# A change to a kernel

A Trainium2 kernel in raw Bass. Each change is traced through the code before it is run; then its result is given, and at the end why.

## The inputs

From the reference program:

~~~python
kernel_name = 'mk_xattn_ffn_d1_seqx_r8_6b2e9e'
~~~

The reference program's inputs, by name, type and shape:

~~~text
x: float32 [32, 128, 128]
ctx_1024: float32 [32, 128, 128]
L0_xattn_Wq: float32 [128, 128]
L0_xattn_bq: float32 [128]
L0_xattn_Wk: float32 [128, 128]
L0_xattn_bk: float32 [128]
L0_xattn_Wv: float32 [128, 128]
L0_xattn_bv: float32 [128]
L0_xattn_Wo: float32 [128, 128]
L0_xattn_bo: float32 [128]
L0_ffn_wqkv: float32 [2, 128, 1536]
L0_ffn_q_scale: float32 [2, 64]
L0_ffn_k_scale: float32 [2, 64]
L0_ffn_wo: float32 [2, 512, 128]
L0_ffn_ln_g: float32 [2, 128]
L0_ffn_ln_b: float32 [2, 128]
L0_ffn_w1: float32 [2, 128, 682]
L0_ffn_b1: float32 [2, 682]
L0_ffn_w2: float32 [2, 341, 128]
L0_ffn_b2: float32 [2, 128]
~~~

## The kernel

This version passes the check below. Parts that the changes do not touch are left out, as marked.

~~~python
from contextlib import ExitStack
import concourse.bass as bass
from concourse import mybir
fp32 = mybir.dt.float32
bf16 = mybir.dt.bfloat16
ALU = mybir.AluOpType
ACT = mybir.ActivationFunctionType
AX = mybir.AxisListType
LEAD = 4
class Signal:
    def __init__(self, sem, per):
        self.sem, self.per = sem, per
def after(signal, g, k=None):
    return (g + LEAD) * signal.per + (signal.per if k is None else k)
def pipeline(eng, step, count, lags):
    head = lags + lags % 2
    for t in range(head):
        step(t, t % 2, lambda lag, t=t: lag <= t)
    with eng.Fori(head // 2, count // 2) as pair:
        step(2 * pair, 0, lambda lag: True)
        step(2 * pair + 1, 1, lambda lag: True)
    for t in range(count, count + lags):
        step(t, t % 2, lambda lag, t=t: t - lag < count)
def build(nc, ins, out):
    x, ctx_in = ins["x"], ins["ctx_1024"]
    NS, T, D = x.shape
    HX, DX = 16, 8
    HL, DL = 8, 64
    LAYERS = ins["L0_ffn_wqkv"].shape[0]
    INNER = HL * DL
    HID = ins["L0_ffn_w2"].shape[1]
    NJ = (HID + 127) // 128
    REST = HID - 128 * (NJ - 1)
    CH = 4
    EPS = 1e-5
    SCALE_X = float(DX) ** -0.5
    SCALE_L = 8.0
    NG, GW, SLOTS = HX // 2, 2 * DX, 6
    KG = SLOTS * GW
    HIGH, MID, LOW = (slice(0, 3), slice(2, 5)), (slice(3, 6, 2), slice(0, 6, 5)), (4, 1)
    X_STAT, X_PROJ, X_ROT, X_SCORE, X_WEIGH, X_Y = range(6)
    L_PROJ, L_ROT, L_SCORE, L_WEIGH = range(4)
    F_STAT, F_NORM, F_UP, F_DOWN = range(4)
    with ExitStack() as ctx:
        def sb(name, shape, dt=fp32):
            return ctx.enter_context(nc.sbuf_tensor(name, shape, dt))
        def signal(name, per=1):
            return Signal(ctx.enter_context(nc.semaphore(name)), per)
        x_all = sb("x_all", [128, NS, D])
        y_all = sb("y_all", [128, NS, D])
        ident = sb("ident", [128, 128])
        identb = sb("identb", [128, 128], bf16)
        shiftm = sb("shiftm", [128, 128])
        bandm = sb("bandm", [128, CH * 128], bf16)
# ... lines 55 to 58 left out
        gmask = sb("gmask", [128, 2])
        selin = sb("selin", [3 * HX, HX])
        sel = sb("sel", [3 * HX, HX, 128], bf16)
        nhalf = sb("nhalf", [128, 2 * HL])
        wx_in = sb("wx_in", [128, 4, D])
# ... lines 64 to 96 left out
        topp = sb("topp", [128, 3, HX], bf16)
        topr = sb("topr", [128, HX])
        topT = sb("topT", [3 * HX, 128], bf16)
# ... lines 100 to 110 left out
        ps = ctx.enter_context(nc.psum_tensor("ps", [128, 8, 512], fp32))
        S = lambda n: ctx.enter_context(nc.semaphore(n))
# ... lines 113 to 119 left out
        x_bias, x_v = signal("x_bias"), signal("x_v")
# ... lines 121 to 124 left out
        x_topp, x_topt, x_toptc = signal("x_topp", 4), signal("x_topt"), signal("x_toptc")
        x_st, x_exp, x_pv = (signal(n, HX // CH) for n in ("x_st", "x_exp", "x_pv"))
        x_rsum, x_o, x_ot, x_otc, x_wo, x_res = (signal(n) for n in ("x_rsum", "x_o", "x_ot", "x_otc", "x_wo", "x_res"))
# ... lines 128 to 141 left out
        def begin(eng, *signals):
            for s in signals:
                eng.sem_inc(s.sem, LEAD * s.per)
        def rows(j):
            return 128 if j < NJ - 1 else REST
        def bc(ap, shape):
            return ap.to_broadcast(shape)
        def settle(eng):
            eng.sem_inc(settled, 1)
# ... lines 151 to 154 left out
        N_CONST = len(consts) + 4
        N_WL, N_WF_IN = 2 + 6, 4 + 2 * NJ + 2
        N_SETUP = 8
        @block.sync
        def _(eng):
# ... lines 160 to 167 left out
            def load(t, p):
                eng.dma_start(x_all[:, bass.ds(t, 1), :], x[bass.ds(t, 1), :, :].rearrange("s t d -> t s d"))\
                   .then_inc(x_in[p], 16)
                eng.dma_start(ctxb[:, p:p + 1, :], ctx_in[bass.ds(t, 1), :, :].rearrange("s t d -> t s d"))\
                   .then_inc(ctx_in_sem[p], 16)
# ... lines 173 to 185 left out
                def of(name):
                    return ins["L0_ffn_" + name][bass.ds(layer, 1)]
# ... lines 188 to 225 left out
            OUT_CHUNKS = 4
# ... lines 227 to 233 left out
        def _(eng):
# ... lines 235 to 243 left out
            def step_x(t, p, active):
                def project_in():
                    g, b = t - X_PROJ, (p - X_PROJ) % 2
                    eng.wait_ge(x_norm.sem, after(x_norm, g))
                    eng.wait_ge(ctx_in_sem[b], 8 * (g - b + 2))
                    eng.wait_ge(x_trc.sem, after(x_trc, g - 1))
                    eng.wait_ge(x_v.sem, after(x_v, g - 2))
                    eng.wait_ge(x_bias.sem, after(x_bias, g - 1))
                    eng.transpose(ps[:, 1, 0:128], xn[:, b, :], ident[:, :])
                    eng.transpose(ps[:, 1, 128:256], ctxb[:, b, :], ident[:, :]).then_inc(x_tr.sem, 1)
                def project_qk():
                    g, b = t - X_PROJ, (p - X_PROJ) % 2
                    eng.wait_ge(x_trc.sem, after(x_trc, g))
                    eng.matmul(ps[:, 1, 256:384], hT[:, b, 0, :], wx[:, 0, :], start=True, stop=True)
                    eng.matmul(ps[:, 1, 384:512], hT[:, b, 1, :], wx[:, 1, :], start=True, stop=True)\
                       .then_inc(x_proj.sem, 1)
                def project_v():
                    g, b = t - X_ROT, (p - X_ROT) % 2
                    eng.wait_ge(x_v.sem, after(x_v, g - 1))
                    eng.wait_ge(x_bias.sem, after(x_bias, g))
                    if active(X_PROJ):
                        eng.wait_ge(x_trc.sem, after(x_trc, g + 1))
                    eng.matmul(ps[:, 1, 0:128], hT[:, b, 1, :], wx[:, 2, :], start=True, stop=True)\
                       .then_inc(x_vproj.sem, 1)
                def parts_T(i):
                    g, b = t - X_SCORE, (p - X_SCORE) % 2
                    eng.wait_ge(x_lo.sem, after(x_lo, g))
                    eng.wait_ge(x_qkc.sem, after(x_qkc, g - 1, i + 3))
                    for n in range(4):
                        mm = eng.matmul(ps[0:KG, 2 + i % 2, n * 128:(n + 1) * 128],
                                        parts[:, b, i // 2, (i % 2) * 4 + n, :, :].rearrange("p s d -> p (s d)"),
                                        identb[:, :], start=True, stop=True)
                    mm.then_inc(x_qkt.sem, 1)
                def scores(c):
                    g, b = t - X_SCORE, (p - X_SCORE) % 2
                    eng.wait_ge(x_qkc.sem, after(x_qkc, g, 3 + c // 2))
                    eng.wait_ge(x_max.sem, after(x_max, g - 1, c + 3))
                    for n in range(2):
                        mm = eng.matmul(ps[:, 4 + c % 2, n * 256:(n + 1) * 256], qx[:, b, 2 * c + n, :],
                                        kx[:, b, 2 * c + n, :, :].rearrange("p a b -> p (a b)"), start=True, stop=True)
                    mm.then_inc(x_s.sem, 1)
                def maxima_T():
                    g = t - X_WEIGH
                    eng.wait_ge(x_topp.sem, after(x_topp, g))
                    eng.wait_ge(x_res.sem, after(x_res, g - 1))
                    eng.matmul(ps[0:3 * HX, 7, 256:384], topp[:, :, :].rearrange("p s h -> p (s h)"), identb[:, :],
                               start=True, stop=True).then_inc(x_topt.sem, 1)
                def scores_T(c):
                    g, b = t - X_WEIGH, (p - X_WEIGH) % 2
                    if c == 0:
                        eng.wait_ge(x_toptc.sem, after(x_toptc, g))
                    eng.wait_ge(x_exp.sem, after(x_exp, g - 1, c + 3))
                    for h in range(c * CH, (c + 1) * CH):
                        dst = ps[:, 6 * (1 - c % 2), (h % CH) * 128:(h % CH + 1) * 128]
                        eng.matmul(dst, sel[:, h, :], topT[:, :], start=True, stop=False)
                        mm = eng.matmul(dst, kx[:, b, h // 2, h % 2, :], qx[:, b, h // 2, :], start=False, stop=True)
                    mm.then_inc(x_st.sem, 1)
                def weigh(c):
                    g, b = t - X_WEIGH, (p - X_WEIGH) % 2
                    eng.wait_ge(x_exp.sem, after(x_exp, g, c + 1))
                    if c == 0:
                        eng.wait_ge(x_v.sem, after(x_v, g))
                    for h in range(c * CH, (c + 1) * CH):
                        mm = eng.matmul(ps[:, 7, h * (DX + 1):(h + 1) * (DX + 1)], probT[:, h, :],
                                        vx[:, b, h, :], start=True, stop=True)
                    mm.then_inc(x_pv.sem, 1)
                def o_T():
                    g = t - X_WEIGH
                    eng.wait_ge(x_o.sem, after(x_o, g))
                    eng.transpose(ps[:, 7, 256:384], o_sb[:, 0:128], ident[:, :]).then_inc(x_ot.sem, 1)
                def project_out():
                    g = t - X_WEIGH
                    eng.wait_ge(x_otc.sem, after(x_otc, g))
                    eng.matmul(ps[:, 7, 384:512], oT[:, 0:128], wx[:, 3, :], start=True, stop=True)\
                       .then_inc(x_wo.sem, 1)
                if active(X_SCORE):
                    parts_T(0)
                    parts_T(1)
                if active(X_PROJ):
                    project_in()
                if active(X_WEIGH):
                    maxima_T()
                if active(X_SCORE):
                    parts_T(2)
                if active(X_WEIGH):
                    scores_T(0)
                if active(X_SCORE):
                    parts_T(3)
                if active(X_WEIGH):
                    scores_T(1)
                    weigh(0)
                if active(X_SCORE):
                    scores(0)
                if active(X_WEIGH):
                    scores_T(2)
                    weigh(1)
                if active(X_SCORE):
                    scores(1)
                if active(X_WEIGH):
                    scores_T(3)
                    weigh(2)
                if active(X_SCORE):
                    scores(2)
                if active(X_WEIGH):
                    weigh(3)
                if active(X_SCORE):
                    scores(3)
                if active(X_ROT):
                    project_v()
                if active(X_PROJ):
                    project_qk()
                if active(X_WEIGH):
                    o_T()
                    project_out()
            pipeline(eng, step_x, NS, X_Y)
            with eng.Fori(0, LAYERS) as layer:
                base = layer * NS
                def step_l(t, p, active):
                    def tokens_T():
                        g, b = base + t - L_PROJ, (p - L_PROJ) % 2
                        eng.wait_ge(l_yb.sem, after(l_yb, g))
                        eng.wait_ge(l_htc.sem, after(l_htc, g - 1))
                        eng.transpose(ps[:, 0, 0:128], yb[:, b, :], ident[:, :]).then_inc(l_ht.sem, 1)
                    def project_qk():
                        g, b = base + t - L_PROJ, (p - L_PROJ) % 2
                        eng.wait_ge(l_htc.sem, after(l_htc, g))
                        eng.wait_ge(l_sq.sem, after(l_sq, g - 1))
                        for c in range(2):
                            mm = eng.matmul(ps[:, 1 + c, :], hT[:, b, 0, :], wqkv[:, c * INNER:(c + 1) * INNER],
                                            start=True, stop=True)
                        mm.then_inc(l_qk.sem, 1)
                    def project_v():
                        g, b = base + t - L_ROT, (p - L_ROT) % 2
                        eng.wait_ge(l_htc.sem, after(l_htc, g))
                        eng.wait_ge(l_v.sem, after(l_v, g - 1))
                        eng.matmul(ps[:, 3, :], hT[:, b, 0, :], wqkv[:, 2 * INNER:3 * INNER],
                                   start=True, stop=True).then_inc(l_vp.sem, 1)
                    def qk_T():
                        g, b = base + t - L_SCORE, (p - L_SCORE) % 2
                        eng.wait_ge(l_rot.sem, after(l_rot, g))
                        eng.wait_ge(l_sub.sem, after(l_sub, g - 1))
                        for i in range(2 * INNER // 128):
                            mm = eng.transpose(ps[:, 4 + i // 4, (i % 4) * 128:(i % 4 + 1) * 128],
                                               rot[:, b, i * 128:(i + 1) * 128], ident[:, :])
                        mm.then_inc(l_qkt.sem, 1)
                    def scores():
                        g, b = base + t - L_SCORE, (p - L_SCORE) % 2
                        eng.wait_ge(l_qktc.sem, after(l_qktc, g))
                        for c in range(2):
                            eng.matmul(ps[:, 4 + c, :], identb[:, :], bandm[:, :], start=True, stop=True)
                        for h in range(HL):
                            r, c, s = DL * (h % 2), h % 2, h // 2
                            q = qkT[r:r + DL, b, s * 128:(s + 1) * 128]
                            k = qkT[r:r + DL, b, INNER + s * 128:INNER + (s + 1) * 128]
                            mm = eng.matmul(ps[:, 4 + c, s * 128:(s + 1) * 128], q, k,
                                            start=False, stop=True, skip_group_check=True)
                            if s == CH - 1:
                                mm.then_inc(l_s.sem, 1)
# ... lines 402 to 412 left out
                    def weigh(c):
                        g, b = base + t - L_WEIGH, (p - L_WEIGH) % 2
                        eng.wait_ge(l_ptc.sem, after(l_ptc, g, c + 1))
                        if c == 0:
                            eng.wait_ge(l_v.sem, after(l_v, g))
                        for s in range(CH):
                            mm = eng.matmul(ps[:, 6 + c, s * (DL + 1):(s + 1) * (DL + 1)],
                                            probT[:, c * CH + s, :], vl[:, b, 2 * s + c, :], start=True, stop=True)
                        mm.then_inc(l_pv.sem, 1)
                    def o_T():
                        g = base + t - L_WEIGH
                        eng.wait_ge(l_o.sem, after(l_o, g))
                        for i in range(INNER // 128):
                            mm = eng.transpose(ps[:, 6, i * 128:(i + 1) * 128],
                                               o_sb[:, i * 128:(i + 1) * 128], ident[:, :])
                        mm.then_inc(l_ot.sem, 1)
                    def project_out():
                        g = base + t - L_WEIGH
                        eng.wait_ge(l_otc.sem, after(l_otc, g))
                        NB = INNER // 128
                        for i in range(NB):
                            mm = eng.matmul(ps[:, 7, 0:128], oT[:, i * 128:(i + 1) * 128], wol[:, i, :],
                                            start=(i == 0), stop=(i == NB - 1))
                        mm.then_inc(l_wo.sem, 1)
# ... lines 437 to 460 left out
                    def shift():
                        g, b = base + t - F_STAT, (p - F_STAT) % 2
                        eng.wait_ge(f_yb.sem, after(f_yb, g))
                        eng.wait_ge(f_norm.sem, after(f_norm, g - 2))
                        eng.matmul(ps[:, 5 * b, 0:D // 2], shiftm[:, :], yb[:, b, D // 2:D], start=True, stop=True)\
                           .then_inc(f_sh.sem, 1)
                    def tokens_T():
                        g, b = base + t - F_NORM, (p - F_NORM) % 2
                        eng.wait_ge(f_norm.sem, after(f_norm, g))
                        eng.wait_ge(f_tc.sem, after(f_tc, g - 1))
                        eng.transpose(ps[:, 1, 0:128], xn[:, b, :], ident[:, :]).then_inc(f_t.sem, 1)
                    def expand():
                        g, b = base + t - F_UP, (p - F_UP) % 2
                        eng.wait_ge(f_tc.sem, after(f_tc, g))
                        eng.wait_ge(f_hid.sem, after(f_hid, g - 2))
                        for half, bank in ((1, 3 + 4 * b), (0, 2 + 4 * b)):
                            for j in range(NJ):
                                lo = half * HID + 128 * j
                                mm = eng.matmul(ps[0:rows(j), bank, j * 128:(j + 1) * 128],
                                                w1[:, lo:lo + rows(j)], hT[:, b, 0, :], start=True, stop=True)
                            mm.then_inc(f_w1.sem, 1)
                    def contract():
                        g, b = base + t - F_DOWN, (p - F_DOWN) % 2
                        eng.wait_ge(f_hid.sem, after(f_hid, g))
                        eng.wait_ge(y_in.sem, after(y_in, g + NS - 1))
                        for j in range(NJ):
                            k = rows(j) + (j == NJ - 1)
                            mm = eng.matmul(ps[:, 4, 0:128], hid[0:k, b, j, :], w2[0:k, j, :],
                                            start=(j == 0), stop=(j == NJ - 1))
                        mm.then_inc(f_w2.sem, 1)
# ... lines 491 to 501 left out
        def _(eng):
            begin(eng, x_trc, x_hi, x_qkc, x_toptc, x_exp, x_otc, l_htc, l_raw, l_sq, l_v, l_qktc, l_exp, l_ptc, l_otc,
                  f_tc, f_gate)
            eng.wait_ge(setup_t, 1)
            eng.activation(wx[:, :, :].rearrange("p a b -> p (a b)"), ps[:, 0, :], ACT.Copy).then_inc(setup_e, 1)
            def step_x(t, p, active):
                def tokens_T():
                    g, b = t - X_PROJ, (p - X_PROJ) % 2
                    eng.wait_ge(x_tr.sem, after(x_tr, g))
                    eng.wait_ge(x_proj.sem, after(x_proj, g - 2))
                    eng.wait_ge(x_vproj.sem, after(x_vproj, g - 2))
                    eng.activation(hT[:, b, :, :].rearrange("p a b -> p (a b)"), ps[:, 1, 0:256], ACT.Copy)\
                       .then_inc(x_trc.sem, 1)
                def high_parts(i):
                    g, b = t - X_ROT, (p - X_ROT) % 2
                    eng.wait_ge(x_rot.sem, after(x_rot, g))
                    eng.wait_ge(x_qkt.sem, after(x_qkt, g - 2))
                    eng.activation(parts[:, b, i, :, HIGH[i], :],
                                   bc(rot[:, b, i * D:(i + 1) * D].rearrange("p (g d) -> p g d", d=GW).unsqueeze(2),
                                      [128, NG, 3, GW]), ACT.Copy).then_inc(x_hi.sem, 1)
                def parts_T(i):
                    g, b = t - X_SCORE, (p - X_SCORE) % 2
                    eng.wait_ge(x_qkt.sem, after(x_qkt, g, i + 1))
                    eng.wait_ge(x_st.sem, after(x_st, g - 2))
                    n = 4 * (i % 2)
                    src = ps[0:KG, 2 + i % 2, :].rearrange("p (g t) -> p g t", t=128)
                    if i < 2:
                        eng.activation(qx[:, b, n:n + 4, :], src, ACT.Copy).then_inc(x_qkc.sem, 1)
                    else:
                        eng.activation(kx[:, b, n:n + 4, 0, :], src, ACT.Copy, scale=gmask[0:KG, 0:1])
                        eng.activation(kx[:, b, n:n + 4, 1, :], src, ACT.Copy, scale=gmask[0:KG, 1:2])\
                           .then_inc(x_qkc.sem, 1)
                def maxima_T():
                    g = t - X_WEIGH
                    eng.wait_ge(x_topt.sem, after(x_topt, g))
                    eng.wait_ge(x_st.sem, after(x_st, g - 1))
                    eng.activation(topT[:, :], ps[0:3 * HX, 7, 256:384], ACT.Copy).then_inc(x_toptc.sem, 1)
                def exps(c):
                    g = t - X_WEIGH
                    eng.wait_ge(x_st.sem, after(x_st, g, c + 1))
                    eng.wait_ge(x_pv.sem, after(x_pv, g - 1, c + 1))
                    eng.activation(probT[:, c * CH:(c + 1) * CH, :].rearrange("p a b -> p (a b)"),
                                   ps[:, 6 * (1 - c % 2), :], ACT.Exp, scale=SCALE_X).then_inc(x_exp.sem, 1)
                def o_T():
                    g = t - X_WEIGH
                    eng.wait_ge(x_ot.sem, after(x_ot, g))
                    eng.wait_ge(x_wo.sem, after(x_wo, g - 1))
                    eng.activation(oT[:, 0:128], ps[:, 7, 256:384], ACT.Copy).then_inc(x_otc.sem, 1)
                if active(X_SCORE):
                    parts_T(0)
                    parts_T(1)
                if active(X_WEIGH):
                    maxima_T()
                if active(X_PROJ):
                    tokens_T()
                if active(X_SCORE):
                    parts_T(2)
                if active(X_WEIGH):
                    exps(0)
                if active(X_SCORE):
                    parts_T(3)
                if active(X_WEIGH):
                    exps(1)
                if active(X_ROT):
                    high_parts(0)
                    high_parts(1)
                if active(X_WEIGH):
                    exps(2)
                    exps(3)
                    o_T()
            pipeline(eng, step_x, NS, X_Y)
            with eng.Fori(0, LAYERS) as layer:
                base = layer * NS
                def step_l(t, p, active):
                    def tokens_T():
                        g, b = base + t - L_PROJ, (p - L_PROJ) % 2
                        eng.wait_ge(l_ht.sem, after(l_ht, g))
                        eng.wait_ge(l_vp.sem, after(l_vp, g - 2))
                        H = D // 2
                        eng.activation(hT[0:H, b, 0, :], ps[0:H, 0, 0:128], ACT.Copy).then_inc(l_htc.sem, 1)
                        eng.activation(hT[H:D, b, 0, 1:128], ps[H:D, 0, 0:127], ACT.Copy).then_inc(l_htc.sem, 1)
                    def prob_T(c):
                        g = base + t - L_WEIGH
                        eng.wait_ge(l_pt.sem, after(l_pt, g, c + 1))
                        eng.wait_ge(l_pv.sem, after(l_pv, g - 1, c + 1))
                        eng.activation(probT[:, c * CH:(c + 1) * CH, :].rearrange("p a b -> p (a b)"),
                                       ps[:, 6 + c, :], ACT.Copy).then_inc(l_ptc.sem, 1)
                    def raw_qk():
                        g, b = base + t - L_PROJ, (p - L_PROJ) % 2
                        eng.wait_ge(l_qk.sem, after(l_qk, g))
                        eng.wait_ge(l_t1.sem, after(l_t1, g - 2))
                        eng.wait_ge(l_t2.sem, after(l_t2, g - 2))
                        eng.activation(raw[:, b, :, :].rearrange("p a b -> p (a b)"),
                                       ps[:, 1:3, :].rearrange("p a b -> p (a b)"), ACT.Copy).then_inc(l_raw.sem, 1)
                    def square_qk():
                        g = base + t - L_PROJ
                        eng.wait_ge(l_ss.sem, after(l_ss, g - 1))
                        eng.activation(sq[:, :], ps[:, 1:3, :].rearrange("p a b -> p (a b)"), ACT.Square)\
                           .then_inc(l_sq.sem, 1)
                    def value():
                        g, b = base + t - L_ROT, (p - L_ROT) % 2
                        eng.wait_ge(l_vp.sem, after(l_vp, g))
                        eng.wait_ge(l_pv.sem, after(l_pv, g - 2))
                        eng.activation(vl[:, b, :, 0:DL], ps[:, 3, :].rearrange("p (h d) -> p h d", d=DL), ACT.Copy)\
                           .then_inc(l_v.sem, 1)
                    def qk_T():
                        g, b = base + t - L_SCORE, (p - L_SCORE) % 2
                        eng.wait_ge(l_qkt.sem, after(l_qkt, g))
                        eng.wait_ge(l_s.sem, after(l_s, g - 2))
                        eng.activation(qkT[:, b, :], ps[:, 4:6, :].rearrange("p a b -> p (a b)"), ACT.Copy)\
                           .then_inc(l_qktc.sem, 1)
                    def exps(c):
                        g, b = base + t - L_SCORE, (p - L_SCORE) % 2
                        eng.wait_ge(l_sub.sem, after(l_sub, g, c + 1))
                        s = prob[:, b, c * CH:(c + 1) * CH, :].rearrange("p a b -> p (a b)")
                        eng.activation(s, s, ACT.Exp, scale=SCALE_L).then_inc(l_exp.sem, 1)
                    def o_T():
                        g = base + t - L_WEIGH
                        eng.wait_ge(l_ot.sem, after(l_ot, g))
                        eng.wait_ge(l_wo.sem, after(l_wo, g - 1))
                        eng.activation(oT[:, :], ps[:, 6, :], ACT.Copy).then_inc(l_otc.sem, 1)
                    if active(L_SCORE):
                        qk_T()
# ... lines 625 to 643 left out
                    def tokens_T():
                        g, b = base + t - F_NORM, (p - F_NORM) % 2
                        eng.wait_ge(f_t.sem, after(f_t, g))
                        eng.wait_ge(f_w1.sem, after(f_w1, g - 2))
                        eng.activation(hT[:, b, 0, :], ps[:, 1, 0:128], ACT.Identity, scale=lgb[:, 0:1],
                                       bias=lgb[:, 1:2]).then_inc(f_tc.sem, 1)
                    def gates():
                        g, b = base + t - F_UP, (p - F_UP) % 2
                        eng.wait_ge(f_w1.sem, after(f_w1, g, 1))
                        eng.wait_ge(f_hid.sem, after(f_hid, g - 2))
                        for j in range(NJ):
                            eng.activation(gate[0:rows(j), b, j, :], ps[0:rows(j), 3 + 4 * b, j * 128:(j + 1) * 128],
                                           ACT.Gelu, bias=b1[0:rows(j), 1, j:j + 1]).then_inc(f_gate.sem, 1)
# ... lines 657 to 663 left out
        def _(eng):
# ... lines 665 to 672 left out
            eng.wait_ge(const_in, 16 * N_CONST)
            eng.tensor_copy(identb[:, :], ident[:, :]).then_inc(setup_v, 1)
            eng.tensor_copy(sel[:, :, :], bc(selin[:, :].unsqueeze(2), [3 * HX, HX, 128])).then_inc(setup_v, 1)
            eng.tensor_copy(bandm[:, :].rearrange("p (a b) -> p a b", a=CH),
                            bc(sq[:, 0:128].unsqueeze(1), [128, CH, 128])).then_inc(setup_v, 1)
            eng.wait_ge(setup_v, N_SETUP)
            def step_x(t, p, active):
# ... lines 680 to 693 left out
                def normalise():
                    g, b = t - X_PROJ, (p - X_PROJ) % 2
                    eng.wait_ge(x_rstd.sem, after(x_rstd, g))
                    eng.wait_ge(x_tr.sem, after(x_tr, g - 2))
                    eng.tensor_scalar(xn[:, b, :].unsqueeze(1), x_all[:, bass.ds(g, 1), :], mv[:, b, 0:1],
                                      rstd[:, b, :], ALU.subtract, ALU.mult).then_inc(x_norm.sem, 1)
                def bias_qk():
                    g = t - X_PROJ
                    eng.wait_ge(x_proj.sem, after(x_proj, g))
                    eng.wait_ge(x_t.sem, after(x_t, g - 1))
                    eng.tensor_tensor(raw[:, 0, 0, 0:256], ps[:, 1, 256:512], biasx[:, 0:256], ALU.add)\
                       .then_inc(x_bias.sem, 1)
                def bias_v():
                    g, b = t - X_ROT, (p - X_ROT) % 2
                    eng.wait_ge(x_vproj.sem, after(x_vproj, g))
                    eng.wait_ge(x_pv.sem, after(x_pv, g - 2))
                    eng.tensor_tensor(vx[:, b, :, 0:DX], ps[:, 1, 0:128].rearrange("p (h d) -> p h d", d=DX),
                                      biasx[:, 256:384].rearrange("p (h d) -> p h d", d=DX), ALU.add)\
                       .then_inc(x_v.sem, 1)
                def rotate():
                    g, b = t - X_ROT, (p - X_ROT) % 2
                    eng.wait_ge(x_t.sem, after(x_t, g))
                    eng.wait_ge(x_rest.sem, after(x_rest, g - 2))
                    eng.tensor_tensor(rot[:, b, 0:256], t1[:, b, 0, 0:256], t2[:, b, 0, 0:256], ALU.add)\
                       .then_inc(x_rot.sem, 1)
                def remainder():
                    g, b = t - X_ROT, (p - X_ROT) % 2
                    eng.wait_ge(x_hi.sem, after(x_hi, g))
                    eng.wait_ge(x_lo.sem, after(x_lo, g - 1))
                    eng.tensor_tensor(rest[:, :].rearrange("p (a g d) -> p a g d", a=2, d=GW),
                                      rot[:, b, 0:256].rearrange("p (a g d) -> p a g d", a=2, d=GW),
                                      parts[:, b, :, :, 2, :], ALU.subtract).then_inc(x_rest.sem, 1)
                def middle_parts(i):
                    g, b = t - X_ROT, (p - X_ROT) % 2
                    eng.wait_ge(x_rest.sem, after(x_rest, g))
                    eng.tensor_copy(parts[:, b, i, :, MID[i], :],
                                    bc(rest[:, i * D:(i + 1) * D].rearrange("p (g d) -> p g d", d=GW).unsqueeze(2),
                                       [128, NG, 2, GW])).then_inc(x_mid.sem, 1)
                def low_parts(i):
                    g, b = t - X_ROT, (p - X_ROT) % 2
                    eng.wait_ge(x_mid.sem, after(x_mid, g, i + 1))
                    eng.tensor_tensor(parts[:, b, i, :, LOW[i], :],
                                      rest[:, i * D:(i + 1) * D].rearrange("p (g d) -> p g d", d=GW),
                                      parts[:, b, i, :, 5, :], ALU.subtract).then_inc(x_lo.sem, 1)
                def maxima(c):
                    g, b = t - X_SCORE, (p - X_SCORE) % 2
                    eng.wait_ge(x_s.sem, after(x_s, g, c + 1))
                    if c == 0:
                        eng.wait_ge(x_topp.sem, after(x_topp, g - 2))
                    eng.tensor_reduce(top[:, b, c * CH:(c + 1) * CH],
                                      ps[:, 4 + c % 2, :].rearrange("p (h k) -> p h k", k=128), AX.X, ALU.max)\
                       .then_inc(x_max.sem, 1)
                def inv_sums():
                    g = t - X_WEIGH
                    eng.wait_ge(x_pv.sem, after(x_pv, g))
                    o = ps[:, 7, 0:HX * (DX + 1)].rearrange("p (h d) -> p h d", d=DX + 1)
                    eng.reciprocal(rsum[:, :].unsqueeze(2), o[:, :, DX:DX + 1]).then_inc(x_rsum.sem, 1)
                def o_norm():
                    g = t - X_WEIGH
                    o = ps[:, 7, 0:HX * (DX + 1)].rearrange("p (h d) -> p h d", d=DX + 1)
                    eng.wait_ge(x_rsum.sem, after(x_rsum, g))
                    eng.wait_ge(x_ot.sem, after(x_ot, g - 1))
                    eng.tensor_tensor(o_sb[:, 0:128].rearrange("p (h d) -> p h d", d=DX), o[:, :, 0:DX],
                                      bc(rsum[:, :].unsqueeze(2), [128, HX, DX]), ALU.mult).then_inc(x_o.sem, 1)
                def residual():
                    g = t - X_WEIGH
                    eng.wait_ge(x_wo.sem, after(x_wo, g))
                    eng.wait_ge(x_bo.sem, after(x_bo, g))
                    xi = x_all[:, bass.ds(g, 1), :]
                    eng.tensor_tensor(xi, ps[:, 7, 384:512].unsqueeze(1), xi, ALU.add).then_inc(x_res.sem, 1)
                def stats2(k):
                    g, b = t - X_Y, (p - X_Y) % 2
                    if k == 0:
                        eng.wait_ge(x_res.sem, after(x_res, g))
                        settle(eng)
                        eng.bn_stats(st2[:, b, :], x_all[:, bass.ds(g, 1), :]).then_inc(x_stat2.sem, 1)
                    if k == 1:
                        eng.wait_ge(x_stat2.sem, after(x_stat2, g))
                        settle(eng)
                        eng.bn_aggr(mv2[:, b, :], st2[:, b, :]).then_inc(x_mv2.sem, 1)
                    if k == 2:
                        eng.wait_ge(x_mv2.sem, after(x_mv2, g))
                        eng.wait_ge(x_rstd2.sem, after(x_rstd2, g - 2))
                        eng.tensor_scalar(ve2[:, b, :], mv2[:, b, 1:2], EPS, None, ALU.add).then_inc(x_ve2.sem, 1)
                def normalise_y():
                    g, b = t - X_Y, (p - X_Y) % 2
                    eng.wait_ge(x_rstd2.sem, after(x_rstd2, g))
                    eng.tensor_scalar(y_all[:, bass.ds(g, 1), :], x_all[:, bass.ds(g, 1), :],
                                      mv2[:, b, 0:1], rstd2[:, b, :], ALU.subtract, ALU.mult).then_inc(y_in.sem, 1)
                if active(X_PROJ):
                    normalise()
                if active(X_STAT):
                    stats(0)
                if active(X_Y):
                    stats2(0)
                if active(X_STAT):
                    stats(1)
                if active(X_Y):
                    stats2(1)
                if active(X_STAT):
                    stats(2)
                if active(X_Y):
                    stats2(2)
                if active(X_ROT):
                    rotate()
                if active(X_Y):
                    normalise_y()
                if active(X_SCORE):
                    maxima(0)
                if active(X_ROT):
                    remainder()
                    middle_parts(0)
                    middle_parts(1)
                if active(X_SCORE):
                    maxima(1)
                if active(X_ROT):
                    low_parts(0)
                    low_parts(1)
                if active(X_SCORE):
                    maxima(2)
                    maxima(3)
                if active(X_WEIGH):
                    inv_sums()
                if active(X_PROJ):
                    bias_qk()
                if active(X_WEIGH):
                    o_norm()
                if active(X_ROT):
                    bias_v()
                if active(X_WEIGH):
                    residual()
            pipeline(eng, step_x, NS, X_Y)
            with eng.Fori(0, LAYERS) as layer:
                base = layer * NS
                eng.memset(hT[:, :, 0, 0:1], 0.0).then_inc(shift_zero, 1)
                eng.wait_ge(wl_in, (layer + 1) * (16 * N_WL))
                eng.wait_ge(l_t2.sem, after(l_t2, base - 1))
                for i in range(4):
                    eng.tensor_tensor(tab[:, i, :], ropel[:, i, :], scales[:, i, :], ALU.mult).then_inc(tab_ready, 1)
                eng.wait_ge(tab_ready, (layer + 1) * 4)
                def step_l(t, p, active):
                    flat = t1[:, 0, :, :].rearrange("p a b -> p (a b)")
                    def cosines():
                        g, b = base + t - L_ROT, (p - L_ROT) % 2
                        eng.wait_ge(l_raw.sem, after(l_raw, g))
                        eng.wait_ge(l_rot.sem, after(l_rot, g - 1))
                        eng.tensor_tensor(t1[:, 0, :, :].rearrange("p a (h d) -> p a h d", d=DL),
                                          raw[:, b, :, :].rearrange("p a (h d) -> p a h d", d=DL),
                                          bc(tab[:, 0:4:2, :].unsqueeze(2), [128, 2, HL, DL]), ALU.mult)\
                           .then_inc(l_t1.sem, 1)
                    def squares():
                        g, b = base + t - L_ROT, (p - L_ROT) % 2
                        eng.wait_ge(l_sq.sem, after(l_sq, g))
                        eng.wait_ge(l_ssc.sem, after(l_ssc, g - 2))
                        eng.tensor_reduce(ss[:, b, :], sq[:, :].rearrange("p (h d) -> p h d", d=DL), AX.X, ALU.add)\
                           .then_inc(l_ss.sem, 1)
                    def add_sines():
                        g, b = base + t - L_ROT, (p - L_ROT) % 2
                        eng.wait_ge(l_t1.sem, after(l_t1, g))
                        eng.wait_ge(l_t2.sem, after(l_t2, g))
                        eng.tensor_tensor(flat, flat, t2[:, b, :, :].rearrange("p a b -> p (a b)"), ALU.add)\
                           .then_inc(l_add.sem, 1)
                    def unit_norm():
                        g, b = base + t - L_ROT, (p - L_ROT) % 2
                        eng.wait_ge(l_add.sem, after(l_add, g))
                        eng.wait_ge(l_rn.sem, after(l_rn, g))
                        eng.wait_ge(l_qkt.sem, after(l_qkt, g - 2))
                        eng.tensor_tensor(rot[:, b, :].rearrange("p (h d) -> p h d", d=DL),
                                          flat.rearrange("p (h d) -> p h d", d=DL),
                                          bc(rn[:, b, :].unsqueeze(2), [128, 2 * HL, DL]), ALU.mult)\
                           .then_inc(l_rot.sem, 1)
                    def maxima(c):
                        g, b = base + t - L_SCORE, (p - L_SCORE) % 2
                        eng.wait_ge(l_s.sem, after(l_s, g, c + 1))
                        eng.tensor_reduce(top[:, b, c * CH:(c + 1) * CH],
                                          ps[:, 4 + c, :].rearrange("p (h k) -> p h k", k=128), AX.X, ALU.max)\
                           .then_inc(l_max.sem, 1)
                    def subtract(c):
                        g, b = base + t - L_SCORE, (p - L_SCORE) % 2
                        eng.wait_ge(l_max.sem, after(l_max, g, c + 1))
                        eng.wait_ge(l_pt.sem, after(l_pt, g - 2, c + 1))
                        eng.tensor_tensor(prob[:, b, c * CH:(c + 1) * CH, :],
                                          ps[:, 4 + c, :].rearrange("p (h k) -> p h k", k=128),
                                          bc(top[:, b, c * CH:(c + 1) * CH].unsqueeze(2), [128, CH, 128]),
                                          ALU.subtract).then_inc(l_sub.sem, 1)
                    def inv_sums(c):
                        g = base + t - L_WEIGH
                        o = ps[:, 6 + c, 0:CH * (DL + 1)].rearrange("p (h d) -> p h d", d=DL + 1)
                        eng.wait_ge(l_pv.sem, after(l_pv, g, c + 1))
                        eng.reciprocal(rsum[:, c * CH:(c + 1) * CH].unsqueeze(2), o[:, :, DL:DL + 1])\
                           .then_inc(l_rsum.sem, 1)
                    def o_norm(c):
                        g = base + t - L_WEIGH
                        o = ps[:, 6 + c, 0:CH * (DL + 1)].rearrange("p (h d) -> p h d", d=DL + 1)
                        eng.wait_ge(l_rsum.sem, after(l_rsum, g, c + 1))
                        eng.wait_ge(l_ot.sem, after(l_ot, g - 1))
                        eng.tensor_tensor(o_sb[:, :].rearrange("p (s c d) -> p c s d", c=2, d=DL)[:, c, :, :],
                                          o[:, :, 0:DL],
                                          bc(rsum[:, c * CH:(c + 1) * CH].unsqueeze(2), [128, CH, DL]),
                                          ALU.mult).then_inc(l_o.sem, 1)
                    def residual():
                        g = base + t - L_WEIGH
                        yi = y_all[:, bass.ds(t - L_WEIGH, 1), :]
                        eng.wait_ge(l_wo.sem, after(l_wo, g))
                        eng.wait_ge(l_yb.sem, after(l_yb, g))
                        eng.tensor_tensor(yi, ps[:, 7, 0:128].unsqueeze(1), yi, ALU.add).then_inc(y_attn.sem, 1)
# ... lines 900 to 918 left out
                def step_f(t, p, active):
                    H = D // 2
# ... lines 921 to 936 left out
                    def normalise():
                        g, b = base + t - F_NORM, (p - F_NORM) % 2
                        eng.wait_ge(f_rstd.sem, after(f_rstd, g))
                        eng.wait_ge(f_t.sem, after(f_t, g - 2))
                        eng.tensor_scalar(xn[:, b, 0:H], yb[:, b, 0:H], mv[:, b, 0:1], rstd[:, b, :],
                                          ALU.subtract, ALU.mult).then_inc(f_norm.sem, 1)
                        eng.tensor_scalar(xn[:, b, H:D], ps[:, 5 * b, 0:H], mv[:, b, 0:1], rstd[:, b, :],
                                          ALU.subtract, ALU.mult).then_inc(f_norm.sem, 1)
                    def gated(j):
                        g, b = base + t - F_UP, (p - F_UP) % 2
                        if j == 0:
                            eng.wait_ge(f_w1.sem, after(f_w1, g))
                            eng.wait_ge(f_w2.sem, after(f_w2, g - 2))
                        n = rows(j)
                        eng.wait_ge(f_gate.sem, after(f_gate, g, j + 1))
                        eng.scalar_tensor_tensor(hid[0:n, b, j, :], ps[0:n, 2 + 4 * b, j * 128:(j + 1) * 128],
                                                 b1[0:n, 0, j:j + 1], gate[0:n, b, j, :], ALU.add, ALU.mult)\
                           .then_inc(f_hid.sem, 1)
                    def residual():
                        g = base + t - F_DOWN
                        yi = y_all[:, bass.ds(t - F_DOWN, 1), :]
                        eng.wait_ge(f_w2.sem, after(f_w2, g))
                        eng.wait_ge(f_yb.sem, after(f_yb, g))
                        eng.tensor_tensor(yi, ps[:, 4, 0:128].unsqueeze(1), yi, ALU.add).then_inc(y_in.sem, 1)
# ... lines 961 to 981 left out
        def _(eng):
# ... lines 983 to 985 left out
            def step_x(t, p, active):
                def inv_std():
                    g, b = t - X_STAT, (p - X_STAT) % 2
                    eng.wait_ge(x_ve.sem, after(x_ve, g))
                    eng.wait_ge(x_norm.sem, after(x_norm, g - 2))
                    eng.tensor_tensor(rstd[:, b, :], ve[:, b, :], nhalf[:, 0:1], ALU.pow).then_inc(x_rstd.sem, 1)
                def rotary():
                    g, b = t - X_ROT, (p - X_ROT) % 2
                    eng.wait_ge(x_bias.sem, after(x_bias, g))
                    eng.wait_ge(x_rot.sem, after(x_rot, g - 2))
                    r = raw[:, 0, 0, 0:256].rearrange("p (h d) -> p h d", d=DX)
# ... lines 997 to 1004 left out
                def split_maxima():
# ... lines 1006 to 1008 left out
                    settle(eng)
                    eng.tensor_copy(topp[:, 0, :], top[:, b, :]).then_inc(x_topp.sem, 1)
                    eng.wait_ge(x_topp.sem, after(x_topp, g, 1))
                    eng.tensor_tensor(topr[:, :], top[:, b, :], topp[:, 0, :], ALU.subtract).then_inc(x_topp.sem, 1)
                    eng.wait_ge(x_topp.sem, after(x_topp, g, 2))
                    settle(eng)
                    eng.tensor_copy(topp[:, 1, :], topr[:, :]).then_inc(x_topp.sem, 1)
                    eng.wait_ge(x_topp.sem, after(x_topp, g, 3))
                    eng.tensor_tensor(topp[:, 2, :], topr[:, :], topp[:, 1, :], ALU.subtract).then_inc(x_topp.sem, 1)
                def add_bo():
                    g = t - X_ROT
                    xi = x_all[:, bass.ds(g, 1), :]
                    eng.wait_ge(x_norm.sem, after(x_norm, g))
                    eng.tensor_tensor(xi, xi, box[:, :].unsqueeze(1), ALU.add).then_inc(x_bo.sem, 1)
                def inv_std2():
                    g, b = t - X_Y, (p - X_Y) % 2
                    eng.wait_ge(x_ve2.sem, after(x_ve2, g))
                    eng.wait_ge(y_in.sem, after(y_in, g - 2))
                    eng.tensor_tensor(rstd2[:, b, :], ve2[:, b, :], nhalf[:, 0:1], ALU.pow).then_inc(x_rstd2.sem, 1)
# ... lines 1028 to 1040 left out
                    def copy_y():
                        g, b = base + t - L_PROJ, (p - L_PROJ) % 2
                        eng.wait_ge(y_in.sem, after(y_in, g))
                        eng.wait_ge(l_ht.sem, after(l_ht, g - 2))
                        settle(eng)
                        eng.tensor_copy(yb[:, b:b + 1, :], y_all[:, bass.ds(t - L_PROJ, 1), :]).then_inc(l_yb.sem, 1)
# ... lines 1047 to 1057 left out
                    def inv_norm():
                        g, b = base + t - L_ROT, (p - L_ROT) % 2
                        eng.wait_ge(l_ss.sem, after(l_ss, g))
                        settle(eng)
                        eng.tensor_scalar(ssc[:, :], ss[:, b, :], 1e-24, 1.0, ALU.max, ALU.mult).then_inc(l_ssc.sem, 1)
                        eng.wait_ge(l_ssc.sem, after(l_ssc, g))
                        eng.wait_ge(l_rot.sem, after(l_rot, g - 2))
                        eng.tensor_tensor(rn[:, b, :], ssc[:, :], nhalf[:, :], ALU.pow).then_inc(l_rn.sem, 1)
# ... lines 1066 to 1073 left out
                    def copy_y():
                        g, b = base + t - F_STAT, (p - F_STAT) % 2
                        eng.wait_ge(y_attn.sem, after(y_attn, g))
                        eng.wait_ge(f_norm.sem, after(f_norm, g - 2))
                        eng.wait_ge(f_sh.sem, after(f_sh, g - 2))
                        settle(eng)
                        eng.tensor_copy(yb[:, b:b + 1, :], y_all[:, bass.ds(t - F_STAT, 1), :]).then_inc(f_yb.sem, 1)
                    def inv_std():
                        g, b = base + t - F_STAT, (p - F_STAT) % 2
                        eng.wait_ge(f_ve.sem, after(f_ve, g))
                        eng.wait_ge(f_norm.sem, after(f_norm, g - 2))
                        eng.tensor_tensor(rstd[:, b, :], ve[:, b, :], nhalf[:, 0:1], ALU.pow).then_inc(f_rstd.sem, 1)
# ... lines 1086 to 1089 left out
_INS = ["x", "ctx_1024", "L0_xattn_Wq", "L0_xattn_bq", "L0_xattn_Wk", "L0_xattn_bk", "L0_xattn_Wv", "L0_xattn_bv",
        "L0_xattn_Wo", "L0_xattn_bo", "L0_ffn_wqkv", "L0_ffn_q_scale", "L0_ffn_k_scale", "L0_ffn_wo", "L0_ffn_ln_g",
        "L0_ffn_ln_b", "L0_ffn_w1", "L0_ffn_b1", "L0_ffn_w2", "L0_ffn_b2"]
def constants(T, DX, HX, DL):
    import numpy as np
    f = np.float32
# ... lines 1096 to 1120 left out
def kernel(**inputs):
# ... lines 1122 to 1127 left out
    ins = {name: nc.dram_tensor(name + "_dram", a.shape, mybir.dt.from_np(a.dtype), kind="ExternalInput").ap()
           for name, a in arrays.items()}
    out = nc.dram_tensor("out_dram", inputs["x"].shape, fp32, kind="ExternalOutput").ap()
# ... lines 1131 to 1134 left out
~~~

## The check

Each version is built for the chip and then run in the instruction-level simulator with its race detector on. The run must end, and the outputs must be finite and agree with the reference within bounds. A version can fail by a data race, a semaphore race, a deadlock, NaN or inf, wrong values, a read of memory that it has not written, or a refusal by the build. The simulator fills memory that was never written with NaN and refuses most reads of bytes that still belong to an earlier tile.

## Change 1, to the kernel above

~~~diff
--- before.py
+++ after.py
@@ -38,7 +38,7 @@
     NG, GW, SLOTS = HX // 2, 2 * DX, 6
     KG = SLOTS * GW
     HIGH, MID, LOW = (slice(0, 3), slice(2, 5)), (slice(3, 6, 2), slice(0, 6, 5)), (4, 1)
-    X_STAT, X_PROJ, X_ROT, X_SCORE, X_WEIGH, X_Y = range(6)
+    X_STAT, X_PROJ, X_ROT, X_SCORE, X_WEIGH, X_OUT, X_Y = range(7)
     L_PROJ, L_ROT, L_SCORE, L_WEIGH = range(4)
     F_STAT, F_NORM, F_UP, F_DOWN = range(4)
     with ExitStack() as ctx:
@@ -285,8 +285,9 @@
                 def maxima_T():
                     g = t - X_WEIGH
                     eng.wait_ge(x_topp.sem, after(x_topp, g))
-                    eng.wait_ge(x_res.sem, after(x_res, g - 1))
-                    eng.matmul(ps[0:3 * HX, 7, 256:384], topp[:, :, :].rearrange("p s h -> p (s h)"), identb[:, :],
+                    eng.wait_ge(x_v.sem, after(x_v, g + 1))
+                    eng.wait_ge(x_bias.sem, after(x_bias, g + 2))
+                    eng.matmul(ps[0:3 * HX, 1, 256:384], topp[:, :, :].rearrange("p s h -> p (s h)"), identb[:, :],
                                start=True, stop=True).then_inc(x_topt.sem, 1)
                 def scores_T(c):
                     g, b = t - X_WEIGH, (p - X_WEIGH) % 2
@@ -303,26 +304,31 @@
                     eng.wait_ge(x_exp.sem, after(x_exp, g, c + 1))
                     if c == 0:
                         eng.wait_ge(x_v.sem, after(x_v, g))
+                        eng.wait_ge(x_res.sem, after(x_res, g - 1))
                     for h in range(c * CH, (c + 1) * CH):
                         mm = eng.matmul(ps[:, 7, h * (DX + 1):(h + 1) * (DX + 1)], probT[:, h, :],
                                         vx[:, b, h, :], start=True, stop=True)
                     mm.then_inc(x_pv.sem, 1)
                 def o_T():
-                    g = t - X_WEIGH
+                    g = t - X_OUT
                     eng.wait_ge(x_o.sem, after(x_o, g))
                     eng.transpose(ps[:, 7, 256:384], o_sb[:, 0:128], ident[:, :]).then_inc(x_ot.sem, 1)
                 def project_out():
-                    g = t - X_WEIGH
+                    g = t - X_OUT
                     eng.wait_ge(x_otc.sem, after(x_otc, g))
                     eng.matmul(ps[:, 7, 384:512], oT[:, 0:128], wx[:, 3, :], start=True, stop=True)\
                        .then_inc(x_wo.sem, 1)
                 if active(X_SCORE):
                     parts_T(0)
                     parts_T(1)
+                if active(X_OUT):
+                    o_T()
                 if active(X_PROJ):
                     project_in()
                 if active(X_WEIGH):
                     maxima_T()
+                if active(X_OUT):
+                    project_out()
                 if active(X_SCORE):
                     parts_T(2)
                 if active(X_WEIGH):
@@ -339,22 +345,19 @@
                     weigh(1)
                 if active(X_SCORE):
                     scores(1)
-                if active(X_WEIGH):
-                    scores_T(3)
-                    weigh(2)
-                if active(X_SCORE):
-                    scores(2)
-                if active(X_WEIGH):
-                    weigh(3)
-                if active(X_SCORE):
-                    scores(3)
                 if active(X_ROT):
                     project_v()
                 if active(X_PROJ):
                     project_qk()
                 if active(X_WEIGH):
-                    o_T()
-                    project_out()
+                    scores_T(3)
+                    weigh(2)
+                if active(X_SCORE):
+                    scores(2)
+                if active(X_WEIGH):
+                    weigh(3)
+                if active(X_SCORE):
+                    scores(3)
             pipeline(eng, step_x, NS, X_Y)
             with eng.Fori(0, LAYERS) as layer:
                 base = layer * NS
@@ -535,7 +538,7 @@
                     g = t - X_WEIGH
                     eng.wait_ge(x_topt.sem, after(x_topt, g))
                     eng.wait_ge(x_st.sem, after(x_st, g - 1))
-                    eng.activation(topT[:, :], ps[0:3 * HX, 7, 256:384], ACT.Copy).then_inc(x_toptc.sem, 1)
+                    eng.activation(topT[:, :], ps[0:3 * HX, 1, 256:384], ACT.Copy).then_inc(x_toptc.sem, 1)
                 def exps(c):
                     g = t - X_WEIGH
                     eng.wait_ge(x_st.sem, after(x_st, g, c + 1))
@@ -543,13 +546,15 @@
                     eng.activation(probT[:, c * CH:(c + 1) * CH, :].rearrange("p a b -> p (a b)"),
                                    ps[:, 6 * (1 - c % 2), :], ACT.Exp, scale=SCALE_X).then_inc(x_exp.sem, 1)
                 def o_T():
-                    g = t - X_WEIGH
+                    g = t - X_OUT
                     eng.wait_ge(x_ot.sem, after(x_ot, g))
                     eng.wait_ge(x_wo.sem, after(x_wo, g - 1))
                     eng.activation(oT[:, 0:128], ps[:, 7, 256:384], ACT.Copy).then_inc(x_otc.sem, 1)
                 if active(X_SCORE):
                     parts_T(0)
                     parts_T(1)
+                if active(X_OUT):
+                    o_T()
                 if active(X_WEIGH):
                     maxima_T()
                 if active(X_PROJ):
@@ -568,7 +573,6 @@
                 if active(X_WEIGH):
                     exps(2)
                     exps(3)
-                    o_T()
             pipeline(eng, step_x, NS, X_Y)
             with eng.Fori(0, LAYERS) as layer:
                 base = layer * NS
@@ -756,7 +760,7 @@
                     eng.tensor_tensor(o_sb[:, 0:128].rearrange("p (h d) -> p h d", d=DX), o[:, :, 0:DX],
                                       bc(rsum[:, :].unsqueeze(2), [128, HX, DX]), ALU.mult).then_inc(x_o.sem, 1)
                 def residual():
-                    g = t - X_WEIGH
+                    g = t - X_OUT
                     eng.wait_ge(x_wo.sem, after(x_wo, g))
                     eng.wait_ge(x_bo.sem, after(x_bo, g))
                     xi = x_all[:, bass.ds(g, 1), :]
@@ -796,6 +800,8 @@
                     stats2(2)
                 if active(X_ROT):
                     rotate()
+                if active(X_OUT):
+                    residual()
                 if active(X_Y):
                     normalise_y()
                 if active(X_SCORE):
@@ -809,19 +815,17 @@
                 if active(X_ROT):
                     low_parts(0)
                     low_parts(1)
+                if active(X_PROJ):
+                    bias_qk()
+                if active(X_ROT):
+                    bias_v()
                 if active(X_SCORE):
                     maxima(2)
                     maxima(3)
                 if active(X_WEIGH):
                     inv_sums()
-                if active(X_PROJ):
-                    bias_qk()
                 if active(X_WEIGH):
                     o_norm()
-                if active(X_ROT):
-                    bias_v()
-                if active(X_WEIGH):
-                    residual()
             pipeline(eng, step_x, NS, X_Y)
             with eng.Fori(0, LAYERS) as layer:
                 base = layer * NS
~~~

### Trace

1. The hunks, in order.
   - Stage constants: `X_OUT` = 5 is added, `X_Y` moves from 5 to 6.
   - PE `maxima_T`: output moves from bank 7 to bank 1, columns 256:384. The `x_res` wait is replaced by `x_v` at `g + 1` and `x_bias` at `g + 2`.
   - PE `weigh(0)`: gains the `x_res` wait at `g - 1`.
   - PE `o_T` and `project_out`: now `g = t - X_OUT`, both issued early in the step (bank 7, `o_sb`, `oT`).
   - PE `project_v` and `project_qk`: moved before `scores_T(3)` (bank 1).
   - ACT `maxima_T`: reads bank 1. ACT `o_T`: g = t-5, moved ahead of `maxima_T`.
   - DVE `residual`: g = t-5, after `rotate`. `bias_qk` and `bias_v` move ahead of `maxima(2)`.

2. Pipeline shape. `head = lags + lags % 2` was 5+1 = 6 and is now 6+0 = 6, so the Fori range is unchanged. The head runs t = 0..5 and the tail t = NS..NS+5. At t=6, the first looped step, `X_Y` handles g=0; at t=NS+5 it handles NS-1. Parity `(p - X_Y) % 2` becomes (p-6)%2, which matches g = t-6.

3. Bank 7 in a middle step, t=6. PE `o_T` has g=1 and waits `x_o` for 1, given by `o_norm` in DVE step 5 after its reads of bank 7. `inv_sums` precedes it, and `o_norm` waits on its semaphore. ACT `o_T` waits `x_ot`, and PE `project_out` waits `x_otc`. DVE `residual` waits `x_wo`. `weigh(0)`, g=2, waits `after(x_res, g - 1)`, tile 1, which is that residual. Columns 0:272 overlap 256:384 only after that wait. The removed `x_res` wait of `maxima_T` protected bank 7, and its replacement stands before the first bank 7 write of `weigh`.

4. Does `maxima_T` collide in bank 1? At t=6 (g=2) the earlier DVE readers are `bias_v` of tile 3 and `bias_qk` of tile 4, both from step 5. The new waits name tile g+1 = 3 for `x_v` and g+2 = 4 for `x_bias`, so they cover both. `project_in`, issued before it, waits for the same tiles. ACT runs `maxima_T` before `tokens_T`, and `eng.wait_ge(x_topt.sem, after(x_topt, g))` keeps both ACT reads behind the PE write. The operand is 48 partitions of fp32, legal for PE output and ACT read.

5. Can the next bank 1 write overtake an ACT read? `project_v` follows `scores_T(0)`, which waits `x_toptc`, so the maxima have been copied. While `X_PROJ` is active, `project_v` also waits `x_trc` at g+1. At t=NS+1 that wait goes away, but no `tokens_T` runs either. `project_qk` waits `x_trc` again. `bias_v` stands behind `bias_qk` on DVE, whose `x_proj` wait puts the `project_qk` write before both reads. No overlap is found.

6. Does the new DVE order make a cycle? `bias_v` at t=6 (g=4) waits all four `x_pv` increments of tile 2, and `weigh(3)` of tile 2 is in the same PE step. `maxima(2)` now stands behind `bias_v`. Before `weigh(3)`, PE needs `scores(2)`: `after(x_max, g - 1, 5)`, which is the first increment of its own tile, from `maxima(0)`. `maxima(0)` is ahead of `bias_v`. `scores_T(3)` needs `x_exp` count 6 from tile g-1, hence `exps(1)`. `exps(2)` and `exps(3)` stand behind `high_parts`, which needs `rotate`, also ahead of `bias_v`. `scores(3)` needs `maxima(1)`, ahead too. PE reaches `weigh(3)`, so the middle steps do not lock.

7. Does `residual` stall DVE? It waits `x_wo`: PE `project_out` stands behind `project_in` and `maxima_T`. These need `x_norm` (`normalise`, first on DVE), biases of the previous step, and `x_topp`, fed by the previous step's maxima. ACT `o_T` stands only behind `parts_T(0)` and `parts_T(1)`. It advances. `stats2(0)` for t-6 waits the residual of the previous step.

8. The forward waits at the ends of the range. The first `maxima_T` is t=4, g=0: `x_v` tile 1 and `x_bias` tile 2 come from DVE step 3, where both stages are active. At t=NS+1, g=NS-3: `x_bias` tile NS-1, present from DVE step NS.
   At t=NS+2, g=NS-2: `active(X_WEIGH)` is `t - 4 < NS`, true. The line is `eng.wait_ge(x_bias.sem, after(x_bias, g + 2))`, tile NS, value (NS+4)+1 = NS+5.

9. Can `x_bias` reach NS+5? `x_bias` has per = 1. `begin` gives LEAD = 4, and `bias_qk` increments once per tile for tiles 0..NS-1, because its guard in the tail is `t - 1 < NS`. The total is NS+4. The `begin` list holding `x_bias` is left out, but `rotary` waits `after(x_bias, g)` and `project_in` waits g-1, both consistent with four lead increments. The only printed increment is in `bias_qk`. With NS = 8 the supply is 12 and the demand 13. The older forward wait in `project_v` is under `if active(X_PROJ):`; the two new ones carry no such guard. `x_v` has the same defect one step later: t=NS+3, g=NS-1, demand NS+5 against NS+4.

10. What follows the stall. PE stops in front of `maxima_T` for tile NS-2, so `x_topt` does not rise, ACT waits in its `maxima_T`, and DVE waits in `residual` for tile NS-3, since `project_out` is behind the stalled PE wait. No printed line after that point adds to `x_bias`; the layer loops use the `l_` and `f_` signals. The stall is permanent.

11. Left-out places: the rest of `step_x` on GpSimd (`rotary`, the opening waits of `split_maxima`, the call order) and of `stats`. The changed `X_Y` reaches `inv_std2`, whose printed waits use g and g-2 consistently. Nothing there is needed for the finding.

12. Weighing. Bank 1 and bank 7 sharing closes through `x_bias`, `x_v`, `x_toptc`, `x_otc` and `x_res`, so no race is expected ahead of the tail. The unguarded `g + 2` wait is one more than every increment the printed code supplies, on every schedule. The forecast is a deadlock in the cross-attention drain at t = NS+2.

Verdict before the run: it deadlocks (chance of passing: 3 in 100).

### Result

The version deadlocked.

~~~text
DeadlockException: Deadlock detected!
simulate(): machine quiescent with 11 timeline(s) still parked — deadlock:
  The program has branches, so an instruction said to be still to come may never run.
  Core 0: PE is stuck at I-1162 (Matmult, kernel.py:290): x_bias (Sem125) is 36 and must be >= 37. Everything found on this core that adds to it has run; DVE I-3454 (TensorTensor, kernel.py:708) is the last in program order.
  Core 0: ACT is stuck at I-2445 (EventSemaphore, just before kernel.py:541): x_topt (Sem139) is 34 and must be >= 35. PE I-1162 (Matmult, kernel.py:290) would add 1, but PE is stuck at it; 1 more instruction would add to it.
  Core 0: PL is stuck at I-4503 (EventSemaphore, just before kernel.py:1014): x_max (Sem137) is 140 and must be >= 144. DVE I-3528 (TensorReduce, kernel.py:747) would add 1, but comes 4 instructions after I-3522, where DVE is stuck; 3 more instructions would add to it.
  Core 0: DVE is stuck at I-3522 (EventSemaphore, just before kernel.py:767): x_wo (Sem148) is 33 and must be >= 34. PE I-1164 (Matmult, kernel.py:319) would add 1, but comes 1 instruction after I-1162, where PE is stuck; 2 more instructions would add to it.
  Core 0: SP is stuck at I-134 (EventSemaphore): l_qk (Sem158) is 4 and must be >= 36. PE I-1356 (Matmult, kernel.py:375) would add 1, but comes 140 instructions after I-1162, where PE is stuck; 5 more instructions would add to it.
~~~

## Trying a fix

Steps 8 and 9 found this: PE I-1162 in `maxima_T` wants x_bias 37 and holds 36, so NS is 32 and tile 32 does not exist. Each forward wait needs its tile's guard: `X_ROT` for `g + 2`, `X_SCORE` for `x_v` at `g + 1`, short one step later.

~~~diff
--- before.py
+++ after.py
@@ -286,6 +286,8 @@
                     g = t - X_WEIGH
                     eng.wait_ge(x_topp.sem, after(x_topp, g))
-                    eng.wait_ge(x_v.sem, after(x_v, g + 1))
-                    eng.wait_ge(x_bias.sem, after(x_bias, g + 2))
+                    if active(X_SCORE):
+                        eng.wait_ge(x_v.sem, after(x_v, g + 1))
+                    if active(X_ROT):
+                        eng.wait_ge(x_bias.sem, after(x_bias, g + 2))
                     eng.matmul(ps[0:3 * HX, 1, 256:384], topp[:, :, :].rearrange("p s h -> p (s h)"), identb[:, :],
                                start=True, stop=True).then_inc(x_topt.sem, 1)
~~~

Tile g+1 is t-3 and tile g+2 is t-2, so the guards keep exactly the waits whose tiles exist. PE waits for x_bias of tile 31 at t=33 and x_v of tile 31 at t=34; the skipped waits come after these, with no further bias read of bank 1. The largest demand becomes 36, which is supplied. The remaining risk is a second fault in the drain or in the left-out GpSimd code; none shows in printed lines. Chance of passing: 90 in 100.

The patched version passed the check.

The run confirms that the drain completes once both waits are guarded; the patched version was not run on a chip. The patch cures the fault, adds no order and gives up no overlap or part of the change. No run tested the `X_SCORE` guard alone. Reading NS = 32 from 36 assumes four lead increments for `x_bias`, likely in a left-out `begin` list.

## Why change 1 failed

The deciding rule comes from the code and the message: a wait may not ask for more than all increments supply. Before the change `maxima_T` wrote bank 7 and waited for `x_res` of tile g - 1, an earlier tile, so it needed no later tile to exist. A chip would hang too; the Trainium skill's page on debugging hangs lists unsatisfiable semaphore waits as a cause.

The trace in hindsight. The forecast was right, and steps 8 and 9 decided it. One detail in step 3 is false: `weigh` writes columns 0:144 of bank 7 (`HX * (DX + 1)` = 16 * 9), not 0:272, so it does not overlap columns 256:384. It shares only the bank with them, and the forecast does not rest on this.

Step 9 used NS = 8 as an example; with its four lead increments, the reported 36 gives 32. Step 10's ACT and DVE stalls match the message.

The `x_v` defect that step 9 places at t = NS+3 was never reached in the failing run, and the patched version guards that wait too. The patched version passed the whole check, so the orderings of steps 3 to 7 hid no further fault that the check could find.

To carry over. When a pipelined step gains a wait on a later tile's semaphore (`g + 1`, `g + 2`), compute its value for the last tiles in the drain and compare it with the total of all increments. Where it asks for more, the wait must be dropped there, its value lowered to one that is supplied, or the missing increments supplied; a guard that holds exactly while that later tile exists does the first.
